# A change to a kernel

A Trainium2 kernel in Tile for eight cores. Each change is traced through the code before it is run; then its result is given, and at the end why.

## The inputs

From the reference program:

~~~python
kernel_name = 'mk_macaron_d2_jaxref_r8_792da3'
~~~

The reference program's inputs, by name, type and shape, before any split over the cores:

~~~text
L0_attn_x: bfloat16 [1, 2048, 128]
L0_attn_wq: bfloat16 [128, 128]
L0_attn_wk: bfloat16 [128, 128]
L0_attn_wv: bfloat16 [128, 128]
L0_attn_wo: bfloat16 [128, 128]
L0_attn_bo: bfloat16 [128]
L0_ffn_Wr: bfloat16 [8, 128]
L0_ffn_W1: bfloat16 [8, 128, 512]
L0_ffn_b1: bfloat16 [8, 512]
L0_ffn_Wo: bfloat16 [512, 128]
L0_ffn_bo: bfloat16 [128]
L0_ffn_gamma: bfloat16 [128]
L0_ffn_beta: bfloat16 [128]
L1_attn_W: bfloat16 [384, 128]
L1_attn_b: bfloat16 [384]
L1_ffn_W1: bfloat16 [512, 128]
L1_ffn_b1: bfloat16 [512]
L1_ffn_W2: bfloat16 [128, 512]
L1_ffn_b2: bfloat16 [128]
~~~

## The kernel

This version passes the check below.

~~~python
import concourse.bass as bass
import concourse.tile as tile
from concourse import mybir
from concourse.kernels.custom_comms.mesh import (
    tile_mesh_allgather_device,
    tile_mesh_alltoall_device,
)
F32 = mybir.dt.float32
F16 = mybir.dt.float16
BF16 = mybir.dt.bfloat16
AX = mybir.AxisListType.X
OP = mybir.AluOpType
ACT = mybir.ActivationFunctionType
GROUPS = [list(range(8))]
D = 128
SCALE = 8.0**-0.5
BIG = -1.0e30
def input_shard_spec():
    col8 = (None, ("core_a", "core_b", "hbm"))
    return {"L0_attn_wq": col8, "L0_attn_wk": col8, "L0_attn_wv": col8}
def kernel(tc: tile.TileContext, ins: dict, outs: list) -> None:
    nc = tc.nc
    out = outs[0]
    pid = nc.sync.partition_id()
    from contextlib import ExitStack
    es = ExitStack()
    with es:
        const = es.enter_context(tc.sbuf_pool(name="const", bufs=1))
        work = es.enter_context(tc.sbuf_pool(name="work", bufs=2))
        ppool = es.enter_context(tc.sbuf_pool(name="ppool", bufs=8))
        ps_s = es.enter_context(tc.psum_pool(name="ps_s", bufs=2))
        ps_t = es.enter_context(tc.psum_pool(name="ps_t", bufs=3))
        ps_c = es.enter_context(tc.psum_pool(name="ps_c", bufs=1))
        ps_m = es.enter_context(tc.psum_pool(name="ps_m", bufs=1))
        xb = const.tile([128, 2, D], BF16, name="xb")
        xsrc = ins["L0_attn_x"][0].rearrange("(k r p) d -> r p k d", k=2, r=8, p=128)
        nc.sync.dma_start(out=xb[:], in_=xsrc[bass.ds(pid, 1)].rearrange("o p k d -> p (o k) d"))
        w1 = const.tile([128, 8, 512], BF16, name="w1")
        w1src = ins["L0_ffn_W1"][:].rearrange("e h i -> h e i")
        for q in range(4):
            eng = nc.sync if q % 2 == 0 else nc.scalar
            eng.dma_start(out=w1[:, 2 * q : 2 * q + 2, :], in_=w1src[:, 2 * q : 2 * q + 2, :])
        wr = const.tile([8, D], BF16, name="wr")
        nc.scalar.dma_start(out=wr[:], in_=ins["L0_ffn_Wr"][:, :])
        b1e = const.tile([128, 512], BF16, name="b1e")
        nc.vector.memset(b1e[:], 0.0)
        nc.scalar.dma_start(out=b1e[0:8, :], in_=ins["L0_ffn_b1"][:, :])
        woe = const.tile([128, 4, D], BF16, name="woe")
        nc.sync.dma_start(out=woe[:], in_=ins["L0_ffn_Wo"][:].rearrange("(b f) d -> f b d", f=128))
        rows = const.tile([128, 4 * D + 512], BF16, name="rows")
        nc.vector.memset(rows[:], 0.0)
        nc.scalar.dma_start(out=rows[0:1, 0:D], in_=ins["L0_ffn_bo"][:].unsqueeze(0))
        nc.scalar.dma_start(out=rows[0:1, D : 2 * D], in_=ins["L0_attn_bo"][:].unsqueeze(0))
        nc.scalar.dma_start(out=rows[0:1, 2 * D : 3 * D], in_=ins["L1_ffn_b2"][:].unsqueeze(0))
        nc.scalar.dma_start(out=rows[0:1, 3 * D : 3 * D + 512], in_=ins["L1_ffn_b1"][:].unsqueeze(0))
        gb = const.tile([1, 2 * D], BF16, name="gb")
        nc.sync.dma_start(out=gb[:, 0:D], in_=ins["L0_ffn_gamma"][:].unsqueeze(0))
        nc.sync.dma_start(out=gb[:, D : 2 * D], in_=ins["L0_ffn_beta"][:].unsqueeze(0))
        wqkv = const.tile([128, 3, 16], BF16, name="wqkv")
        nc.sync.dma_start(out=wqkv[:, 0, :], in_=ins["L0_attn_wq"][:, :])
        nc.sync.dma_start(out=wqkv[:, 1, :], in_=ins["L0_attn_wk"][:, :])
        nc.sync.dma_start(out=wqkv[:, 2, :], in_=ins["L0_attn_wv"][:, :])
        wo = const.tile([128, D], BF16, name="wo")
        nc.sync.dma_start(out=wo[:], in_=ins["L0_attn_wo"][:, :])
        w3 = const.tile([16, 3, D], BF16, name="w3")
        w3src = ins["L1_attn_W"][:].rearrange("(i r o) c -> r o i c", i=3, r=8, o=16)
        nc.sync.dma_start(out=w3[:], in_=w3src[bass.ds(pid, 1)].rearrange("u o i c -> (u o) i c"))
        b3 = const.tile([16, 3], BF16, name="b3")
        b3src = ins["L1_attn_b"][:].rearrange("(i r o) -> r o i", i=3, r=8, o=16)
        nc.sync.dma_start(
            out=b3[:], in_=b3src[bass.ds(pid, 1)].rearrange("u o i -> (u o) i"),
            allow_slow_non_contiguous=True,
        )
        f1 = const.tile([128, 4, D], BF16, name="f1")
        nc.scalar.dma_start(out=f1[:], in_=ins["L1_ffn_W1"][:].rearrange("(b f) c -> f b c", f=128))
        f2 = const.tile([128, 512], BF16, name="f2")
        nc.scalar.dma_start(out=f2[:], in_=ins["L1_ffn_W2"][:, :])
        idb = const.tile([128, 128], BF16, name="idb")
        nc.gpsimd.memset(idb[:], 0.0)
        nc.gpsimd.affine_select(
            out=idb[:], in_=idb[:], compare_op=OP.not_equal, fill=1.0, base=0,
            pattern=[[-1, 128]], channel_multiplier=1,
        )
        id16 = const.tile([128, 128], F16, name="id16")
        nc.gpsimd.tensor_copy(out=id16[:], in_=idb[:])
        mask_ts = const.tile([128, 512], BF16, name="mask_ts")
        nc.gpsimd.memset(mask_ts[:], 0.0)
        nc.gpsimd.affine_select(
            out=mask_ts[:, 384:512], in_=mask_ts[:, 384:512], compare_op=OP.is_ge, fill=BIG, base=0,
            pattern=[[-1, 128]], channel_multiplier=1,
        )
        i64 = const.tile([128, 64], BF16, name="i64")
        nc.gpsimd.tensor_tensor(out=i64[:], in0=idb[:, 0:64], in1=idb[:, 64:128], op=OP.add)
        maskh = const.tile([128, 2, 128], BF16, name="maskh")
        nc.gpsimd.memset(maskh[:], 0.0)
        for h in range(2):
            nc.gpsimd.affine_select(
                out=maskh[64 * h : 64 * h + 64], in_=maskh[64 * h : 64 * h + 64], compare_op=OP.is_ge, fill=BIG,
                base=0, pattern=[[64, 2], [-1, 128]], channel_multiplier=1,
            )
        ones = const.tile([128, 512], BF16, name="ones")
        nc.vector.memset(ones[:], 1.0)
        onesf = const.tile([128, 128], F32, name="onesf")
        nc.vector.memset(onesf[:], 1.0)
        floor8 = const.tile([128, 8], F32, name="floor8")
        nc.vector.memset(floor8[:], -3.0e38)
        mhalf = const.tile([128, 2], F32, name="mhalf")
        nc.vector.memset(mhalf[:], -0.5)
        x = const.tile([128, 2, D], F32, name="x")
        nc.vector.tensor_copy(out=x[:], in_=xb[:])
        def psum_m(name):
            return ps_m.tile([128, 512], F32, name=name, tag="m")
        def rstd_of(mv, n, eps):
            rs = work.tile([128, n], F32, name="rs", tag=f"rs{n}")
            ve = work.tile([128, n], F32, name="ve", tag=f"ve{n}")
            nc.vector.tensor_scalar(out=ve[:], in0=mv[:, :, 1], scalar1=eps, scalar2=None, op0=OP.add)
            nc.gpsimd.tensor_tensor(out=rs[:], in0=ve[:], in1=mhalf[:, 0:n], op=OP.pow)
            return rs
        def stats(srcs, eps):
            n = len(srcs)
            st = work.tile([128, n, 6], F32, name="st", tag=f"st{n}")
            mv = work.tile([128, n, 2], F32, name="mv", tag=f"mv{n}")
            for i, s in enumerate(srcs):
                nc.vector.bn_stats(out=st[:, i, :], in_=s)
                nc.vector.bn_aggr(out=mv[:, i, :], in_=st[:, i, :])
            return mv, rstd_of(mv, n, eps)
        def layernorm16(ks):
            mv, rs = stats([x[:, k, :] for k in ks], 1e-5)
            xn = work.tile([128, len(ks), D], F16, name="xn", tag=f"xn{len(ks)}")
            for i, k in enumerate(ks):
                nc.vector.tensor_scalar(
                    out=xn[:, i, :], in0=x[:, k, :], scalar1=mv[:, i, 0:1],
                    scalar2=rs[:, i : i + 1], op0=OP.subtract, op1=OP.mult,
                )
            return xn
        def transpose16(xn, n):
            pt = misc(n, 128)
            for i in range(n):
                nc.tensor.matmul(pt[:, i, :], lhsT=xn[:, i, :], rhs=id16[:], start=True, stop=True)
            xt = work.tile([128, n, 128], F16, name="xt", tag=f"xt{n}")
            nc.vector.tensor_copy(out=xt[:], in_=pt)
            return xt
        bank = ps_c.tile([128, 2, 512], F32, name="bank", tag="c")
        def misc(*shape):
            return ps_m.tile([128, *shape], F32, name="misc", tag="m")[:]
        pg = psum_m("pg")
        nc.tensor.matmul(pg[:, 0 : 2 * D], lhsT=ones[0:1, 0:128], rhs=gb[:], start=True, stop=True)
        gbB = const.tile([128, 2, D], F32, name="gbB")
        nc.vector.tensor_scalar(
            out=gbB[:], in0=pg[:, 0 : 2 * D].rearrange("p (a d) -> p a d", a=2),
            scalar1=0.5, scalar2=None, op0=OP.mult,
        )
        pw = ps_m.tile([128, 8], BF16, name="pw", tag="m")
        nc.tensor.transpose(pw[:], wr[:], idb[0:8, 0:8])
        wrT = const.tile([128, 8], BF16, name="wrT")
        nc.vector.tensor_copy(out=wrT[:], in_=pw[:])
        sel8 = const.tile([128, 8, 128], F16, name="sel8")
        nc.vector.tensor_copy(out=sel8[:], in_=id16[:, 0:8].unsqueeze(2).broadcast_to([128, 8, 128]))
        mask0 = const.tile([128, 128], F16, name="mask0")
        nc.vector.memset(mask0[:], 0.0)
        mask1 = const.tile([128, 128], F16, name="mask1")
        nc.vector.memset(mask1[:], 0.0)
        masks = [mask0, mask1]
        pm = const.tile([128, 9], F32, name="pm")
        nc.vector.memset(pm[:], -3.0e38)
        def moe(k, early=False):
            xn = layernorm16([k])
            xt = transpose16(xn, 1)
            pl = misc(8)
            nc.tensor.matmul(pl, lhsT=xt[:, 0, :], rhs=wrT[:], start=True, stop=True)
            nc.vector.tensor_tensor_scan(
                out=pm[:, 1:9], data0=pl, data1=floor8[:], initial=-3.0e38, op0=OP.max, op1=OP.max,
            )
            ge = work.tile([128, 9], F32, name="ge")
            nc.vector.tensor_scalar(out=ge[:], in0=pm[:], scalar1=pm[:, 8:9], scalar2=None, op0=OP.is_ge)
            mask = masks[k]
            nc.vector.tensor_tensor(out=mask[:, 0:8], in0=ge[:, 1:9], in1=ge[:, 0:8], op=OP.subtract)
            pmt = misc(128)
            nc.tensor.matmul(pmt, lhsT=mask[:], rhs=id16[:], start=True, stop=True)
            mT = work.tile([128, 128], F16, name="mT")
            nc.vector.tensor_copy(out=mT[:], in_=pmt)
            xm = work.tile([128, 8, 128], F16, name="xm")
            for half in range(2):
                if early:
                    px = ps_t.tile([128, 4, 128], F32, name="px", tag="t")
                else:
                    px = ps_m.tile([128, 4, 128], F32, name="px", tag="m")
                for e in range(4):
                    nc.tensor.matmul(px[:, e, :], lhsT=sel8[:, 4 * half + e, :], rhs=mT[:], start=True, stop=True)
                nc.vector.tensor_tensor(
                    out=xm[:, 4 * half : 4 * half + 4, :], in0=px[:],
                    in1=xt[:].broadcast_to([128, 4, 128]), op=OP.mult,
                )
            if early:
                ph = ps_s.tile([128, 4, 128], F32, name="ph", tag="s")
            else:
                ph = ps_m.tile([128, 4, 128], F32, name="ph", tag="m")
            g = work.tile([128, 4, 128], F16, name="g")
            for f in range(0, 4):
                for e in range(8):
                    nc.tensor.matmul(
                        ph[:, f, :], lhsT=w1[:, e, 128 * f : 128 * f + 128], rhs=xm[:, e, :],
                        start=e == 0, stop=False,
                    )
                nc.tensor.matmul(
                    ph[:, f, :], lhsT=b1e[:, 128 * f : 128 * f + 128], rhs=mT[:], start=False, stop=True
                )
            nc.scalar.activation(out=g[:], in_=ph[:], func=ACT.Gelu)
            py = misc(D)
            nc.tensor.matmul(py, lhsT=xt[:, 0, :], rhs=id16[:], start=True, stop=False)
            nc.tensor.matmul(py, lhsT=ones[:, 0:128], rhs=rows[:, 0:D], start=False, stop=False)
            for f in range(4):
                nc.tensor.matmul(py, lhsT=g[:, f, :], rhs=woe[:, f, :], start=False, stop=f == 3)
            xbeta = work.tile([128, D], F32, name="xbeta")
            nc.gpsimd.tensor_tensor(out=xbeta[:], in0=x[:, k, :], in1=gbB[:, 1, :], op=OP.add)
            mv, rs = stats([py], 1e-12)
            yg = work.tile([128, D], F32, name="yg")
            nc.vector.scalar_tensor_tensor(
                out=yg[:], in0=py, scalar=mv[:, 0, 0:1], in1=gbB[:, 0, :], op0=OP.subtract, op1=OP.mult,
            )
            nc.vector.scalar_tensor_tensor(
                out=x[:, k, :], in0=yg[:], scalar=rs[:, 0:1], in1=xbeta[:], op0=OP.mult, op1=OP.add,
            )
        w1q = const.tile([128, 512], F16, name="w1q")
        w2q = const.tile([128, 4, D], F16, name="w2q")
        def quantize(src_flat, dst, name):
            s = work.tile([128, 1], F32, name="qs")
            nc.vector.tensor_reduce(out=s[:], in_=src_flat, axis=AX, op=OP.add, apply_absolute_value=True)
            pq = psum_m("pq")
            nc.tensor.matmul(pq[:, 0:1], lhsT=onesf[:], rhs=s[:], start=True, stop=True)
            thr = work.tile([128, 2], F32, name="thr")
            nc.vector.tensor_scalar(
                out=thr[:, 0:1], in0=pq[:, 0:1], scalar1=0.5 / 65536, scalar2=0.5e-5, op0=OP.mult, op1=OP.add
            )
            nc.vector.tensor_scalar(
                out=thr[:, 1:2], in0=thr[:, 0:1], scalar1=-1.0, scalar2=None, op0=OP.mult
            )
            lo = work.tile([128, 512], F16, name="qlo")
            nc.vector.tensor_scalar(out=lo[:], in0=src_flat, scalar1=thr[:, 1:2], scalar2=None, op0=OP.is_lt)
            qt = work.tile([128, 512], F16, name="qt")
            nc.vector.scalar_tensor_tensor(
                out=qt[:], in0=src_flat, scalar=thr[:, 0:1], in1=lo[:], op0=OP.is_gt, op1=OP.subtract
            )
            pt = ps_m.tile([128, 4, 128], F16, name="pqt", tag="m")
            for b in range(4):
                nc.tensor.transpose(pt[:, b, :], qt[:, 128 * b : 128 * b + 128], id16[:])
            nc.vector.tensor_copy(out=dst, in_=pt[:])
        def ffn(ks):
            n = len(ks)
            xn = layernorm16(ks)
            xt = transpose16(xn, n)
            h = work.tile([128, 4, n, 128], F16, name="h", tag=f"h{n}")
            for i in range(n):
                ph = ps_m.tile([128, 4, 128], F32, name="pf", tag="m")
                for f in range(4):
                    nc.tensor.matmul(
                        ph[:, f, :], lhsT=w1q[:, 128 * f : 128 * f + 128], rhs=xt[:, i, :], start=True, stop=False
                    )
                    nc.tensor.matmul(
                        ph[:, f, :], lhsT=rows[:, 3 * D + 128 * f : 3 * D + 128 * f + 128],
                        rhs=ones[:, 0:128], start=False, stop=True,
                    )
                nc.scalar.activation(out=h[:, :, i, :], in_=ph[:], func=ACT.Relu)
                po = misc(D)
                for f in range(4):
                    nc.tensor.matmul(po, lhsT=h[:, f, i, :], rhs=w2q[:, f, :], start=f == 0, stop=False)
                nc.tensor.matmul(
                    po, lhsT=ones[:, 0:128], rhs=rows[:, 2 * D : 3 * D], start=False, stop=True
                )
                k = ks[i]
                nc.vector.scalar_tensor_tensor(
                    out=x[:, k, :], in0=po, scalar=0.5, in1=x[:, k, :], op0=OP.mult, op1=OP.add
                )
        class Attn:
            pass
        def make_attn(idx):
            a = Attn()
            a.idx = idx
            a.wq = const.tile([128, 128], BF16, name=f"wq{idx}")
            a.wk = const.tile([128, 128], BF16, name=f"wk{idx}")
            a.wv = const.tile([128, 16], BF16, name=f"wv{idx}")
            a.kb = const.tile([128, 1], F32, name=f"kb{idx}")
            a.qb = const.tile([128, 1], F32, name=f"qb{idx}")
            nc.gpsimd.memset(a.wq[:], 0.0)
            nc.gpsimd.memset(a.wk[:], 0.0)
            nc.gpsimd.memset(a.kb[:], 1.0)
            nc.gpsimd.affine_select(
                out=a.kb[:], in_=a.kb[:], compare_op=OP.is_equal, fill=0.0, base=-8,
                pattern=[[0, 1]], channel_multiplier=1,
            )
            t2 = const.tile([128, 1], F32, name=f"kbt{idx}")
            nc.gpsimd.memset(t2[:], 1.0)
            nc.gpsimd.affine_select(
                out=t2[:], in_=t2[:], compare_op=OP.is_equal, fill=0.0, base=-72,
                pattern=[[0, 1]], channel_multiplier=1,
            )
            nc.gpsimd.tensor_tensor(out=a.kb[:], in0=a.kb[:], in1=t2[:], op=OP.add)
            if idx == 0:
                nc.gpsimd.tensor_copy(
                    out=wview(a.wq), in_=wqkv[:, 0, :].rearrange("p (h d) -> p h d", h=2)
                )
                nc.gpsimd.tensor_copy(
                    out=wview(a.wk), in_=wqkv[:, 1, :].rearrange("p (h d) -> p h d", h=2)
                )
                nc.gpsimd.tensor_copy(out=a.wv[:], in_=wqkv[:, 2, :])
                a.bvB = None
            else:
                p3 = ps_m.tile([128, 3, 16], BF16, name="p3", tag="m")
                for i in range(3):
                    nc.tensor.transpose(p3[:, i, :], w3[:, i, :], idb[0:16, 0:16])
                for i, w in ((0, a.wq), (1, a.wk)):
                    nc.vector.tensor_copy(
                        out=wview(w), in_=p3[:, i, :].rearrange("p (h d) -> p h d", h=2)
                    )
                nc.vector.tensor_copy(out=a.wv[:], in_=p3[:, 2, :])
                sel = const.tile([16, 128], BF16, name="sel")
                nc.gpsimd.memset(sel[:], 0.0)
                nc.gpsimd.tensor_copy(
                    out=wview(sel),
                    in_=idb[0:16, 0:16].rearrange("p (h d) -> p h d", h=2),
                )
                pb = psum_m("pb")
                nc.tensor.matmul(pb[:, 0:2], lhsT=sel[:], rhs=b3[:, 0:2], start=True, stop=True)
                nc.vector.tensor_copy(out=a.qb[:], in_=pb[:, 0:1])
                nc.vector.scalar_tensor_tensor(
                    out=a.kb[:], in0=pb[:, 1:2], scalar=SCALE, in1=a.kb[:], op0=OP.mult, op1=OP.add
                )
                dv = const.tile([16, 16], F32, name="dv")
                nc.vector.tensor_scalar(
                    out=dv[:], in0=idb[0:16, 0:16], scalar1=b3[:, 2:3], scalar2=None, op0=OP.mult
                )
                pv = psum_m("pvb")
                nc.tensor.matmul(pv[:, 0:16], lhsT=onesf[0:16, :], rhs=dv[:], start=True, stop=True)
                a.bvB = const.tile([128, 16], F32, name="bvB")
                nc.vector.tensor_copy(out=a.bvB[:], in_=pv[:, 0:16])
            a.k = [const.tile([128, 512], F16, name=f"k{idx}_{t}") for t in range(4)]
            a.qs = [const.tile([128, 512], F16, name=f"qs{idx}_{t}") for t in range(4)]
            a.mneg = const.tile([128, 16, 2], F16, name=f"mneg{idx}")
            a.v = [const.tile([128, 4, 2, 9], F16, name=f"v{idx}_{t}") for t in range(4)]
            for t in range(4):
                nc.gpsimd.memset(a.v[t][:], 1.0)
            a.xall = [const.tile([128, 8, 128], F16, name=f"xall{idx}_{k}") for k in range(2)]
            a.send = [const.tile([128, 8, 16], F16, name=f"send{idx}_{k}") for k in range(2)]
            a.recv = [const.tile([128, 8, 16], F16, name=f"recv{idx}_{k}") for k in range(2)]
            return a
        def wview(w):
            return w[:].rearrange("p (h z) -> p h z", h=2)[:, :, 0:8]
        def gather(a, k):
            xn = layernorm16([k])
            xt = transpose16(xn, 1)
            tile_mesh_allgather_device(
                tc, a.xall[k][:], xt[:, 0, :], "R p f -> S p R f", replica_groups=GROUPS
            )
        def project(a, T):
            xa = a.xall[T // 2][:, 4 * (T % 2) : 4 * (T % 2) + 4, :]
            pk = ps_s.tile([128, 512], F32, name="pk", tag="s")
            nc.tensor.matmul(pk[:], lhsT=a.wk[:], rhs=xa, start=True, stop=True)
            nc.scalar.activation(
                out=a.k[T][:], in_=pk[:], func=ACT.Identity, scale=SCALE, bias=a.kb[:, 0:1]
            )
            pq = ps_s.tile([128, 512], F32, name="pqq", tag="s")
            nc.tensor.matmul(pq[:], lhsT=a.wq[:], rhs=xa, start=True, stop=True)
            if a.bvB is None:
                nc.scalar.copy(out=a.qs[T][:], in_=pq[:])
            else:
                nc.scalar.activation(
                    out=a.qs[T][:], in_=pq[:], func=ACT.Identity, bias=a.qb[:, 0:1]
                )
            pv = ps_s.tile([128, 4, 2, 8], F32, name="pvv", tag="s")
            for b in range(4):
                nc.tensor.matmul(
                    pv[:, b, :, :], lhsT=xa[:, b, :], rhs=a.wv[:], start=True, stop=True
                )
            if a.bvB is None:
                nc.vector.tensor_copy(out=a.v[T][:, :, :, 0:8], in_=pv[:])
            else:
                nc.vector.tensor_tensor(
                    out=a.v[T][:, :, :, 0:8], in0=pv[:],
                    in1=a.bvB[:].rearrange("p (h d) -> p h d", h=2).unsqueeze(1).broadcast_to([128, 4, 2, 8]),
                    op=OP.add,
                )
        def maxes(a, j):
            T, i, nch = j // 4, j % 4, j // 4 + 1
            part = work.tile([128, 2, 4], F32, name="part", bufs=4)
            mdst = a.mneg[:, j, :]
            for c in range(nch):
                w = 512 if c < T else 128 * (i + 1)
                ps = []
                for h in range(2):
                    p = ps_s.tile([128, 512], F32, name="psS", tag="s")
                    nc.tensor.matmul(
                        p[:, 0:w], lhsT=a.qs[T][64 * h : 64 * h + 64, 128 * i : 128 * i + 128],
                        rhs=a.k[c][64 * h : 64 * h + 64, 0:w], start=True, stop=True,
                    )
                    ps.append(p)
                for h in range(2):
                    p = ps[h]
                    if c == T:
                        junk = work.tile([128, 512], BF16, name="junk")
                        nc.vector.tensor_tensor_reduce(
                            out=junk[:, 0:w], in0=p[:, 0:w], in1=mask_ts[:, 512 - w : 512], scale=1.0,
                            scalar=-3.0e38, op0=OP.add, op1=OP.max, accum_out=part[:, h, c : c + 1],
                        )
                    else:
                        nc.vector.tensor_reduce(
                            out=part[:, h, c : c + 1], in_=p[:, 0:w], axis=AX, op=OP.max
                        )
            nc.vector.tensor_reduce(out=mdst, in_=part[:, :, 0:nch], axis=AX, op=OP.max, negate=True)
            for h in range(2):
                nc.sync.dma_start(
                    out=a.qs[T][64 * h + 8 : 64 * h + 9, 128 * i : 128 * i + 128],
                    in_=a.mneg[:, j, h : h + 1], allow_slow_non_contiguous=True,
                )
        zero16 = const.tile([128, 128], F16, name="zero16")
        nc.vector.memset(zero16[:], 0.0)
        def exps(a, j):
            T, i, nch = j // 4, j % 4, j // 4 + 1
            z = 72 * (T % 2)
            cv = bank[:, :, z : z + 72].rearrange("p u (i h d) -> p u i h d", i=4, h=2)
            if i == 0:
                for u in range(2):
                    nc.tensor.matmul(
                        bank[:, u, z : z + 72], lhsT=zero16[64 * u : 64 * u + 64, :],
                        rhs=ones[64 * u : 64 * u + 64, 0:72], start=True, stop=True, skip_group_check=True,
                    )
            q = a.qs[T][:, 128 * i : 128 * i + 128]
            for c in range(nch):
                nb = min(4, j + 1 - 4 * c)
                ps = [ps_t.tile([128, 512], F32, name="psT", tag="t") for h in range(2)]
                for b in range(nb):
                    for h in range(2):
                        nc.tensor.matmul(
                            ps[h][:, 128 * b : 128 * b + 128],
                            lhsT=a.k[c][64 * h : 64 * h + 64, 128 * b : 128 * b + 128],
                            rhs=q[64 * h : 64 * h + 64, :], start=True, stop=True, skip_group_check=True,
                        )
                if c == T:
                    off = 128 * (nb - 1)
                    for u in range(2):
                        for h in range(2):
                            lo = 64 * h
                            nc.tensor.matmul(
                                ps[h][:, off + 64 * u : off + 64 * u + 64], lhsT=maskh[lo : lo + 64, u, :],
                                rhs=i64[lo : lo + 64, :], start=False, stop=True, skip_group_check=True,
                            )
                for h in range(2):
                    pt = ppool.tile([128, 512], F16, name="pexp", tag="pexp")
                    nc.scalar.activation(
                        out=pt[:, 0 : 128 * nb], in_=ps[h][:, 0 : 128 * nb], func=ACT.Exp
                    )
                    for b in range(nb):
                        for u in range(2):
                            nc.tensor.matmul(
                                cv[:, u, i, h, :], lhsT=pt[64 * u : 64 * u + 64, 128 * b : 128 * b + 128],
                                rhs=a.v[c][64 * u : 64 * u + 64, b, h, :], start=False, stop=True,
                                skip_group_check=True,
                            )
            if i < 3:
                return
            c0 = work.tile([128, 2, 4, 2, 9], F32, name="c0")
            nc.scalar.copy(out=c0[:].rearrange("p u i h d -> p u (i h d)"), in_=bank[:, :, z : z + 72])
            c1 = work.tile([128, 4, 2, 9], F32, name="c1")
            nc.gpsimd.tensor_tensor(out=c1[:], in0=c0[:, 0], in1=c0[:, 1], op=OP.add)
            rc = work.tile([128, 4, 2], F32, name="rc")
            nc.vector.reciprocal(out=rc[:], in_=c1[:, :, :, 8])
            dst = a.send[T // 2][:, 4 * (T % 2) : 4 * (T % 2) + 4, :].rearrange("p r (h d) -> p r h d", h=2)
            nc.gpsimd.tensor_tensor(
                out=dst, in0=c1[:, :, :, 0:8], in1=rc[:].unsqueeze(3).broadcast_to([128, 4, 2, 8]), op=OP.mult
            )
        def back(a, k):
            tile_mesh_alltoall_device(tc, a.recv[k][:], a.send[k][:], replica_groups=GROUPS)
            if a.idx == 0:
                ct = transpose16(a.recv[k][:].rearrange("p r c -> p (r c)").unsqueeze(1), 1)
                po = misc(D)
                nc.tensor.matmul(po, lhsT=ct[:, 0, :], rhs=wo[:], start=True, stop=False)
                nc.tensor.matmul(
                    po, lhsT=ones[:, 0:128], rhs=rows[:, D : 2 * D], start=False, stop=True
                )
                nc.vector.tensor_tensor(out=x[:, k, :], in0=x[:, k, :], in1=po, op=OP.add)
            else:
                nc.vector.tensor_tensor(
                    out=x[:, k, :], in0=x[:, k, :],
                    in1=a.recv[k][:].rearrange("p r c -> p (r c)"), op=OP.add,
                )
        a0 = make_attn(0)
        moe(0, early=True)
        gather(a0, 0)
        project(a0, 0)
        project(a0, 1)
        moe(1)
        gather(a0, 1)
        def mid(k):
            back(a0, k)
            moe(k)
            ffn([k])
            gather(a1, k)
        maxes(a0, 0)
        maxes(a0, 1)
        for j in range(16):
            if j == 4:
                project(a0, 2)
                project(a0, 3)
            if j < 14:
                maxes(a0, j + 2)
            if j == 15:
                project(a1, 0)
                project(a1, 1)
                maxes(a1, 0)
                maxes(a1, 1)
            exps(a0, j)
            if j == 3:
                quantize(f1[:].rearrange("p b c -> p (b c)"), w1q[:].rearrange("p (b f) -> p b f", b=4), "f1")
                quantize(f2[:], w2q[:], "f2")
                a1 = make_attn(1)
            if j == 7:
                mid(0)
        mid(1)
        for j in range(16):
            if j == 6:
                project(a1, 2)
                project(a1, 3)
            if j < 14:
                maxes(a1, j + 2)
            exps(a1, j)
            if j == 7:
                back(a1, 0)
                ffn([0])
        back(a1, 1)
        ffn([1])
        xo = const.tile([128, 2, D], BF16, name="xo")
        nc.vector.tensor_copy(out=xo[:], in_=x[:])
        xg = const.tile([128, 8, 2 * D], BF16, name="xg")
        tile_mesh_allgather_device(
            tc, xg[:], xo[:].rearrange("p k d -> p (k d)"), "R p f -> S p R f", replica_groups=GROUPS
        )
        osrc = out[0].rearrange("(k r p) d -> p r k d", k=2, r=8, p=128)
        xgv = xg[:].rearrange("p r (k d) -> p r k d", k=2)
        for k in range(2):
            eng = nc.sync if k == 0 else nc.scalar
            eng.dma_start(out=osrc[:, :, k, :], in_=xgv[:, :, k, :])
~~~

## The check

Each version is built for the chip and then run in the instruction-level simulator with its race detector on. The run must end, and the outputs must be finite and agree with the reference within bounds. A version can fail by a data race, a semaphore race, a deadlock, NaN or inf, wrong values, a read of memory that it has not written, or a refusal by the build. The simulator fills memory that was never written with NaN and refuses most reads of bytes that still belong to an earlier tile. Tile gives a tile its slot at its first write; tiles of one tag take their slots in the order in which the code first writes them, while other ready work may be reordered; a deadlock over slots is found when the kernel is built. The race detector takes semaphore waits and drains, with what follows from them, as order. Queue order serves between TensorE's matmuls and transposes, except in the row-tile case below; on another engine it does not order a compute instruction's write after an earlier compute instruction's read, whatever the distance. It also counts as data races, when nothing orders them, two engines on one PSUM bank and 32-partition quadrant, reads included; two matmuls from different row tiles of one tiling mode into one bank and quadrant; and two Pool instructions in which different Q7 cores both read or both write the same 16 partitions, the cores being counted from each operand's start partition. A wait on an engine's compute instruction covers its earlier compute instructions. Most reads of SBUF or PSUM bytes last written under another tensor's name are refused, padding included.

## Change 1, to the kernel above

~~~diff
--- before.py
+++ after.py
@@ -443,6 +443,11 @@
                                 ps[h][:, off + 64 * u : off + 64 * u + 64], lhsT=maskh[lo : lo + 64, u, :],
                                 rhs=i64[lo : lo + 64, :], start=False, stop=True, skip_group_check=True,
                             )
+                for u in range(2):
+                    nc.tensor.matmul(
+                        bank[:, u, 144:512], lhsT=zero16[64 * u : 64 * u + 64, :],
+                        rhs=ones[64 * u : 64 * u + 64, 0:368], start=True, stop=True, skip_group_check=True,
+                    )
                 for h in range(2):
                     pt = ppool.tile([128, 512], F16, name="pexp", tag="pexp")
                     nc.scalar.activation(
~~~

### Trace

1. The diff has one hunk, in `exps`. Inside `for c in range(nch)`, after the mask matmuls and before the `h` loop, it adds two matmuls per chunk (`u` = 0, 1). Each writes `bank[:, u, 144:512]` from `zero16` and `ones[..., 0:368]` with `start=True, stop=True`. It touches the PSUM tile `bank` (pool `ps_c`, tag "c"). No new tile, tag or semaphore is written by hand.

2. Operand legality. `zero16` is [128,128] F16, and the lhsT slice has 64 rows by 128 columns. `ones` is [128,512] BF16, so 0:368 is inside it. The output has 368 fp32 columns, and 144 + 368 = 512, which ends exactly at the end of the row. The existing seed matmul uses the same dtype pair and the same 64-row slices. The width is at most 512 and the output stays in one bank. Both inputs are filled by Vector memsets long before the loop. Nothing here is refused or unwritten.

3. Bank geometry. `bank` is `ps_c.tile([128, 2, 512], F32)`. Each `u` is 512 × 4 = 2048 bytes, exactly one PSUM bank. So `bank[:, u, 144:512]` shares its bank with `bank[:, u, 0:144]`, where both accumulators `z` = 0 and `z` = 72 live.

4. Could different row tiles meet in one bank? The added matmul for `u` reads rows 64u..64u+63 and writes bank `u`. The accumulating matmul uses `lhsT=pt[64 * u : 64 * u + 64, ...]` and writes `cv[:, u, ...]`, also bank `u`. The seed matches as well. Each bank therefore sees a single row tile, and between those TensorE instructions queue order is enough.

5. Does the ScalarE read collide? `nc.scalar.copy(..., in_=bank[:, :, z : z + 72])` at `i == 3` reads both banks. The following PE write is the next group's seed, in the same tensor and bank; Tile orders two engines on one bank. The new matmuls come behind that seed in program order. No unordered pair appears.

6. What does `start=True` do to the accumulators? The PSUM page of the Trainium skill states that a matmul with the first flag clears the written-bits of the whole 2 KiB bank over the quadrants it writes, whichever columns it names. The output covers 128 partitions, so all four quadrants of bank `u` are cleared, columns 0:144 included. The data stays, but the next `start=False` matmul on such a column overwrites it.

7. First trips, T = 0: `j` = 0, `nch` = 1. The seed writes zeros into columns 0:72 and sets their bits. The new matmul clears those bits and sets 144:512. Then `cv[:, u, 0, h, :]` at `b` = 0 overwrites the zero, which equals adding to it. At `j` = 3, `b` = 0 overwrites and `b` = 1..3 add, because nothing clears inside one chunk. Columns finished for earlier `i` keep their data. T = 0 is right.

8. Middle trip, `j` = 4: T = 1, `i` = 0, `z` = 72, `nch` = 2. At `c` = 0, `nb` = 4 and four key blocks sum into columns 72:90, both `h`. At `c` = 1 the new matmuls clear the bits again; then `b` = 0 (`nb` = 1) is issued with `start=False`, finds the bit clear and overwrites. The sum over keys 0..511 is lost, numerator and ones column 8 alike.

9. Last trip, `j` = 15: `nch` = 4, so the clear runs before each of `c` = 0..3. Only the four blocks of `c` = 3 survive, and keys 0..1535 vanish. At `j` = 12 only one 128-key block survives; its first row sees one unmasked key, so its output becomes its own value vector instead of an average over 1537 keys.

10. Might the clears run earlier and do no harm? They name disjoint columns, but they lie in the same bank of the same tensor and are traced between the chunks. In that queue order each clear falls between `c` and `c+1`. A floating order is not shown by the printed lines.

11. Is the result non-finite? Column 8 keeps the diagonal chunk's exponentials. They are positive unless the score lies far below the row maximum, which ordinary layernormed inputs do not suggest. Division stays finite, so the error is a wrong average, normalised consistently.

12. Weighing: the build, the row tiles and the cross-engine order close. The bit clear is met on every query tile with T ≥ 1, three quarters of the tokens, in both layers, and enters `x` through `back`. The forecast is finite but wrong values, the remaining doubt being how wide the bounds are.

Verdict before the run: it gives wrong values (chance of passing: 5 in 100).

### Result

The version produced NaN or inf.

~~~text
concourse.bass_interp.WorkerFailure: Worker process crashed during simulation: 1 (exit code 1), 6 (exit code 1)
Worker 1 raised bass_rust.NonfiniteError: rc_1787 has 16 nonfinite elements, 0.1953125%
(The other workers' errors are in this exception's `raised`, and on stderr.)
~~~

## Trying a fix

Steps 6, 8 and 9 found the fault. Worker 1's 16 nonfinite elements in `rc_1787` are likely reciprocals of column-8 sums whose surviving F16 exponentials underflowed to zero. A repair must add without clearing, in columns already opened by the seed; the cut message hides worker 6's error.

~~~diff
--- before.py
+++ after.py
@@ -421,6 +421,6 @@
                 for u in range(2):
                     nc.tensor.matmul(
-                        bank[:, u, z : z + 72], lhsT=zero16[64 * u : 64 * u + 64, :],
-                        rhs=ones[64 * u : 64 * u + 64, 0:72], start=True, stop=True, skip_group_check=True,
+                        bank[:, u, z:512], lhsT=zero16[64 * u : 64 * u + 64, :],
+                        rhs=ones[64 * u : 64 * u + 64, 0 : 512 - z], start=True, stop=True, skip_group_check=True,
                     )
             q = a.qs[T][:, 128 * i : 128 * i + 128]
@@ -447,5 +447,5 @@
                     nc.tensor.matmul(
                         bank[:, u, 144:512], lhsT=zero16[64 * u : 64 * u + 64, :],
-                        rhs=ones[64 * u : 64 * u + 64, 0:368], start=True, stop=True, skip_group_check=True,
+                        rhs=ones[64 * u : 64 * u + 64, 0:368], start=False, stop=True, skip_group_check=True,
                     )
                 for h in range(2):
~~~

The per-chunk matmuls now add zero to zeroed columns and clear nothing, so all key blocks sum. The seed covers at most 512 columns. With `z` = 0 it also zeroes 72:144, but the preceding group's copy has read them and Tile orders that read first. Row tiles, tiles and PSUM space stay the same. The small doubt is how the wider overlap affects scheduling. Chance of passing: 92 in 100.

The patched version passed the check.

The run confirms the two edits together, in the simulator and not on a chip. No run separates them or proves the underflow. The patch cures the fault and keeps both matmuls per chunk. "A repair must add [...] in columns already opened by the seed" is too strong: the 72-column seed already clears the bank's bits, so by the written-bits rule `start=False` alone would overwrite columns 144:512 with zeros first. The wider seed gives up its confinement to one accumulator.

## Why change 1 failed

The rule, from the Trainium skill's PSUM page, is that a first-flag matmul clears the written-bits of its whole 2 KiB bank on the quadrants it writes. The passing kernel had no first-flag write to `bank` between the chunks of one query tile; its seed runs only at `i == 0`, before the group's sums. On a chip the sums would be lost too, by the measured rule; whether inf appears there was not run.

The trace in hindsight. Steps 6, 7 and 8 and the key count of step 9 reached the cause; step 11 closed the symptom wrongly. It said the exponentials "are positive unless the score lies far below the row maximum, which ordinary layernormed inputs do not suggest". The spread of q·k scores depends on projection weights as well, and no number was set against the F16 range, where an exponential rounds to zero some 17 below the maximum. Step 12 and the verdict repeated the error by forecasting finite values.

Three printed facts opened the question: `pt = ppool.tile([128, 512], F16, ...)`, a maximum taken over all `nch` chunks in `part`, and a bare `nc.vector.reciprocal` of column 8. In the passing kernel the chunk holding the maximum contributes an exponential near one; the clear removes that guarantee. Step 9's example, the first row of `j` = 12 with a single diagonal key, is just where a zero denominator is easiest, so its claim that the output becomes its own value vector fails if that exponential rounds to zero. The code shows the risk of inf; the drawn inputs that decide it are not printed.

To carry over. When a change adds a first-flag matmul in a bank and quadrant with an open accumulation, trace which partial sums are lost, then ask whether a softmax denominator can lose the chunk holding its maximum and round to zero before a reciprocal.
